# A change to a kernel

A Trainium2 kernel in Tile for eight cores. Each change is traced through the code before it is run; then its result is given, and at the end why.

## The inputs

From the reference program:

~~~python
kernel_name = 'mk_prb_d1_jaxref_r8_2254c7'
~~~

The reference program's inputs, by name, type and shape, before any split over the cores:

~~~text
L0_attn_x: bfloat16 [2, 1024, 512]
L0_attn_wq_a: bfloat16 [192, 512]
L0_attn_q_norm_w: bfloat16 [192]
L0_attn_wq_b: bfloat16 [6144, 192]
L0_attn_wkv_a: bfloat16 [128, 512]
L0_attn_kv_norm_w: bfloat16 [64]
L0_attn_wkv_b: bfloat16 [8192, 64]
L0_attn_wo: bfloat16 [512, 4096]
L0_ffn_w12: bfloat16 [1024, 512]
L0_ffn_b12: bfloat16 [1024]
L0_ffn_w3: bfloat16 [512, 512]
L0_ffn_b3: bfloat16 [512]
~~~

## The kernel

This version passes the check below.

~~~python
from collections import deque
import numpy as np
import ml_dtypes
import concourse.bass as bass
from concourse import mybir
BF = mybir.dt.bfloat16
F16 = mybir.dt.float16
F32 = mybir.dt.float32
AF = mybir.ActivationFunctionType
ALU = mybir.AluOpType
ET = mybir.EngineType
G8 = [list(range(8))]
C8 = ("core_a", "core_b", "hbm")
def input_shard_spec():
    return {
        "L0_attn_x": ("core_a", None, None),
        "L0_attn_wq_b": (C8, None),
        "L0_attn_wkv_b": (C8, None),
        "L0_attn_wo": (None, C8),
        "L0_ffn_w12": (C8, None),
        "L0_ffn_w3": (C8, None),
    }
def _tables():
    bf = ml_dtypes.bfloat16
    ident = np.eye(128, dtype=np.float32)
    perm = np.zeros((128, 128), np.float32)
    for hh in range(2):
        for i in range(32):
            for two in range(2):
                perm[hh * 64 + 2 * i + two, hh * 64 + two * 32 + i] = 1
    swap = np.zeros((128, 128), np.float32)
    swap[np.arange(128) ^ 32, np.arange(128)] = 1
    const = np.concatenate([ident, perm, swap], axis=1).astype(bf)
    freqs = (1.0 / 10000.0 ** (np.arange(0, 64, 2, dtype=np.float32) / np.float32(64))).astype(np.float32)
    tabk = np.zeros((4, 128, 128), np.float32)
    tabq = np.zeros((4, 128, 512), np.float32)
    mask = np.zeros((4, 128, 128), np.float32)
    p = np.arange(128)
    for j in range(4):
        tok = 4 * np.arange(256) + j
        ang = (tok[None, :].astype(np.float32) * freqs[p % 32][:, None]).astype(np.float32)
        sign = np.where((p % 64) < 32, -1.0, 1.0)[:, None]
        tabq[j, :, 0:256] = np.cos(ang)
        tabq[j, :, 256:512] = np.sin(ang) * sign
        for i in range(2):
            t = (512 * i + 4 * p + j)[:, None].astype(np.float32)
            a = (t * freqs[None, :]).astype(np.float32)
            tabk[j, :, 32 * i:32 * i + 32] = np.cos(a)
            tabk[j, :, 64 + 32 * i:96 + 32 * i] = np.sin(a)
        key = 4 * (p % 32) + p // 32
        ok = (key[:, None] <= (4 * np.arange(32) + j)[None, :]).astype(np.float32)
        mask[j] = np.tile(ok, (1, 4))
    col = np.arange(1024)
    tok = 128 * (col // 128) + 4 * (col % 32) + (col % 128) // 32
    thr = np.zeros((4, 128, 32), np.float32)
    for j in range(4):
        thr[j] = 128 * (np.arange(32) % 8)[None, :] + (4 * (p % 32) + j)[:, None]
    return const, tabk, tabq.astype(np.float16), mask.astype(bf), tok.astype(np.float32)[None, :], thr
def kernel(tc, ins, outs):
    nc = tc.nc
    out = outs[0]
    x = ins["L0_attn_x"]
    const_np, tabk_np, tabq_np, mask_np, tok_np, thr_np = _tables()
    const_d = nc.inline_tensor(const_np, name="const_tab")
    tabk_d = nc.inline_tensor(tabk_np, name="ropek_tab")
    tabq_d = nc.inline_tensor(tabq_np, name="ropeq_tab")
    tok_d = nc.inline_tensor(tok_np, name="tok_tab")
    thr_d = nc.inline_tensor(thr_np, name="thr_tab")
    mask_d = nc.inline_tensor(mask_np, name="mask_tab")
    with (
        tc.sbuf_pool(name="sb", bufs=1) as sb,
        tc.sbuf_pool(name="wk", bufs=2) as wk,
        tc.sbuf_pool(name="pt", bufs=6) as pt,
        tc.psum_pool(name="ps", bufs=1) as ps,
    ):
        def S_tile(shape, dt, name):
            return ps.tile(shape, dt, tag="S", bufs=3, name=name)
        def M_tile(shape, dt, name):
            return ps.tile(shape, dt, tag="M", bufs=2, name=name)
        W1all = sb.tile([128, 2, 8, 512], BF, name="W1all")
        kall = sb.tile([128, 8, 256], BF, name="kall")
        fall = sb.tile([128, 8, 768], BF, name="fall")
        oall = sb.tile([128, 2, 8, 512], BF, name="oall")
        og = sb.tile([128, 8 * 1026], BF, name="og")
        ogr = sb.tile([128, 8, 1024], BF, name="redo_og")
        def row(ap):
            return ap.rearrange("j p f -> p (j f)")
        cst = sb.tile([128, 384], BF, name="cst")
        wqn = sb.tile([128, 4, 192], BF, name="wqn")
        wkvb = sb.tile([128, 8, 64], BF, name="wkvb")
        wqp = sb.tile([64, 4, 192], BF, name="wqp")
        wkva = sb.tile([128, 512], BF, name="wkva")
        wqa = sb.tile([96, 2, 512], BF, name="wqa")
        w12 = sb.tile([128, 512], BF, name="w12")
        w3 = sb.tile([64, 512], BF, name="w3")
        xq = sb.tile([128, 2, 512], BF, name="xq")
        tabk = sb.tile([128, 128], F32, name="tabk")
        tabq = sb.tile([128, 512], F16, name="tabq")
        mask = sb.tile([128, 128], BF, name="mask")
        wo = sb.tile([128, 4, 512], BF, name="wo")
        kvw = sb.tile([128, 64], BF, name="kvw")
        b3 = sb.tile([128, 512], BF, name="b3")
        qnw_b = sb.tile([96, 2], BF, name="qnw_b")
        b12_b = sb.tile([128, 8], BF, name="b12_b")
        wqb = ins["L0_attn_wq_b"].rearrange("(h d) k -> d h k", h=4)
        man = tc.manual_schedule(engines={ET.PE, ET.Activation, ET.DVE, ET.Pool, ET.SP})
        col = tc.collective(replica_groups=G8, shared_outs=[W1all[:], kall[:], fall[:], oall[:], og[:], ogr[:]], sems=10, stream="w")
        ident, perm_p, perm_s = cst[:, 0:128], cst[:, 128:256], cst[:, 256:384]
        epsq = sb.tile([128, 2], F32, name="epsq")
        wd = sb.tile([128, 512], BF, name="wd")
        Cv = sb.tile([128, 8, 65], BF, name="Cv")
        def rstd_of(dst, var, eps, mul, n):
            t = wk.tile([128, n], F32, tag="rs_t", name="rs_t")
            nc.scalar.activation(out=t[:], in_=var, func=AF.Ln, scale=mul, bias=epsq[:, eps:eps + 1])
            nc.scalar.activation(out=dst, in_=t[:], func=AF.Exp, scale=-0.5)
        with man, col as cc:
            j_sp = nc.sync.partition_id() % 4
            b_dve = nc.vector.partition_id() // 4
            nc.gpsimd.memset(wd[:], 0.0)
            nc.gpsimd.memset(epsq[:, 0:1], 1e-5)
            nc.gpsimd.memset(epsq[:, 1:2], 1e-6)
            nc.gpsimd.memset(Cv[:, :, 64:65], 1.0)
            xs = x[0].rearrange("(i p j) h -> p i j h", p=128, j=4)
            nc.scalar.dma_start(out=cst[:], in_=const_d[:, :])
            nc.scalar.dma_start(out=wkva[:], in_=ins["L0_attn_wkv_a"][:, :])
            nc.scalar.dma_start(out=wqn[:], in_=wqb[0:128])
            nc.sync.dma_start(out=xq[:], in_=xs[:, :, bass.ds(j_sp, 1), :].rearrange("p i j h -> p i (j h)"))
            nc.scalar.dma_start(out=wkvb[:], in_=ins["L0_attn_wkv_b"].rearrange("(h d) c -> d h c", d=128))
            nc.scalar.preload_act_table_set("natural_log_exp_and_others")
            nc.sync.dma_start(out=wqa[:], in_=ins["L0_attn_wq_a"].rearrange("(k p) h -> p k h", p=96))
            nc.sync.dma_start(out=wqp[:], in_=wqb[128:192])
            nc.sync.dma_start(out=tabk[:], in_=row(tabk_d[bass.ds(j_sp, 1), :, :]))
            nc.sync.dma_start(out=kvw[:], in_=ins["L0_attn_kv_norm_w"].rearrange("(o c) -> o c", o=1).to_broadcast([128, 64]))
            nc.sync.dma_start(out=qnw_b[:], in_=ins["L0_attn_q_norm_w"].rearrange("(k p) -> p k", p=96))
            nc.sync.dma_start(out=tabq[:], in_=row(tabq_d[bass.ds(j_sp, 1), :, :]))
            nc.sync.dma_start(out=mask[:], in_=row(mask_d[bass.ds(j_sp, 1), :, :]))
            nc.sync.dma_start(out=w12[:], in_=ins["L0_ffn_w12"][:, :])
            nc.sync.dma_start(out=w3[:], in_=ins["L0_ffn_w3"][:, :])
            def late_loads():
                nc.vector.tensor_copy(out=wo[0:1, 0, 0:1], in_=kpay[0:1, 0:1])
                nc.sync.dma_start(out=wo[:], in_=ins["L0_attn_wo"].rearrange("(n p) d -> p n d", p=128))
                nc.sync.dma_start(out=b12_b[:], in_=ins["L0_ffn_b12"].rearrange("(r p) -> p r", p=128))
                nc.sync.dma_start(out=b3[:], in_=ins["L0_ffn_b3"].rearrange("(o c) -> o c", o=1).to_broadcast([128, 512]))
            s_w1, s_k, s_f, s_o, s_g = cc.sems[0:2], cc.sems[2], cc.sems[3], cc.sems[4:6], cc.sems[6:10]
            def send(dst, src, sem):
                inc = cc.remote_dma_broadcast_einops(dst, src, remote_sem=sem, repeat="R p f -> S p R f")
                cc.wait_inc(sem, inc, acquire=[dst])
            def bank(tag, shape, dt, name):
                return ps.tile(shape, dt, tag=tag, bufs=1, name=name)
            wps = bank("pv1", [128, 512], F32, "wps")
            def spin(n, w=512):
                for _ in range(n):
                    nc.tensor.matmul(wps[:, 0:w], wd[:, 0:128], wd[:, 0:w], start=True, stop=True)
            spin(6)
            wkvaT = sb.tile([128, 4, 128], BF, name="wkvaT")
            pst = S_tile([128, 4, 128], BF, "wkvaT_ps")
            for kc in range(4):
                nc.tensor.transpose(pst[:, kc, :], wkva[:, 128 * kc:128 * kc + 128], ident)
            nc.scalar.copy(out=wkvaT[:], in_=pst[:])
            st = sb.tile([128, 2, 6], F32, name="st")
            mv = sb.tile([128, 2, 2], F32, name="mv")
            for i in range(2):
                nc.vector.bn_stats(out=st[:, i, :], in_=xq[:, i, :])
                nc.vector.bn_aggr(out=mv[:, i, :], in_=st[:, i, :])
            rs = sb.tile([128, 2], F32, name="rs")
            rstd_of(rs[:], mv[:, :, 1], 0, 1.0, 2)
            xn = sb.tile([128, 2, 512], BF, name="xn")
            for i in range(2):
                nc.vector.tensor_scalar(out=xn[:, i, :], in0=xq[:, i, :], scalar1=mv[:, i, 0:1], scalar2=rs[:, i:i + 1],
                                        op0=ALU.subtract, op1=ALU.mult)
            W1 = sb.tile([96, 2, 2, 2, 128], BF, name="W1")
            spin(3)
            wqaT = sb.tile([128, 4, 192], BF, name="wqaT")
            pst = bank("acc", [128, 4, 192], BF, "wqaT_ps")
            qcps = S_tile([96, 2, 2, 2, 64], F32, "qc_ps")
            for p in range(2):
                for kh in range(2):
                    for hh in range(2):
                        h = 2 * p + hh
                        nc.tensor.matmul(qcps[:, p, kh, 1 - hh, :], wqn[:, h, 96 * kh:96 * kh + 96], wkvb[:, 2 * h, :],
                                         start=True, stop=True)
            spin(2, 256)
            for kc in range(4):
                for kh in range(2):
                    nc.tensor.transpose(pst[:, kc, 96 * kh:96 * kh + 96], wqa[:, kh, 128 * kc:128 * kc + 128], ident[0:96, 0:96])
            nc.scalar.copy(out=wqaT[:], in_=pst[:])
            peps = S_tile([96, 2, 2, 2, 64], BF, "pe_ps")
            for h in range(4):
                for kh in range(2):
                    nc.tensor.transpose(peps[:, h // 2, kh, h % 2, :], wqp[:, h, 96 * kh:96 * kh + 96], perm_p[0:64, 0:64])
            def w1_send(p):
                send(W1all[0:96, p], W1[:, p].rearrange("a t k c -> a (t k c)"), s_w1[p])
            xT = sb.tile([128, 4, 256], BF, name="xT")
            for i in range(2):
                px = M_tile([128, 4, 128], BF, "xT_ps")
                for kc in range(4):
                    nc.tensor.transpose(px[:, kc, :], xn[:, i, 128 * kc:128 * kc + 128], ident)
                if i == 0:
                    nc.scalar.copy(out=xT[:, :, 0:128], in_=px[:])
                else:
                    nc.vector.tensor_copy(out=xT[:, :, 128:256], in_=px[:])
            nc.scalar.copy(out=W1[:, :, 0].rearrange("a p k c -> a p (k c)"), in_=qcps[:].rearrange("a p k h c -> a p (k h c)"))
            nc.vector.tensor_copy(out=W1[:, 0, 1], in_=peps[:, 0].rearrange("a k h c -> a k (h c)"))
            w1_send(0)
            kvps = bank("pv0", [128, 2, 128], F32, "kv_ps")
            spin(2)
            for i in range(2):
                for kc in range(4):
                    nc.tensor.matmul(kvps[:, i, :], xT[:, kc, 128 * i:128 * i + 128], wkvaT[:, kc, :], start=kc == 0, stop=kc == 3)
            qaps = S_tile([128, 2, 192], F32, "qa_ps")
            for i in range(2):
                for kc in range(4):
                    nc.tensor.matmul(qaps[:, i, :], xT[:, kc, 128 * i:128 * i + 128], wqaT[:, kc, :], start=kc == 0, stop=kc == 3)
            spin(3)
            ssq = sb.tile([128, 2], F32, name="kssq")
            junk = sb.tile([128, 192], F32, name="junk")
            for i in range(2):
                nc.scalar.activation(out=junk[:, 0:64], in_=kvps[:, i, 0:64], func=AF.Square, accum_out=ssq[:, i:i + 1])
            kcat = sb.tile([128, 2, 128], BF, name="kcat")
            kpay = sb.tile([128, 256], BF, name="kpay")
            pe = kvps[:, :, 64:128].rearrange("p i (f two) -> p two i f", two=2)
            ck = tabk[:, 0:64].rearrange("p (i f) -> p i f", i=2)
            sk = tabk[:, 64:128].rearrange("p (i f) -> p i f", i=2)
            rt = sb.tile([128, 4, 2, 32], F32, name="rt")
            nc.vector.tensor_tensor(out=rt[:, 0], in0=pe[:, 0], in1=ck, op=ALU.mult)
            nc.vector.tensor_tensor(out=rt[:, 1], in0=pe[:, 1], in1=sk, op=ALU.mult)
            krs = sb.tile([128, 2], F32, name="krs")
            rstd_of(krs[:], ssq[:], 1, 1.0 / 64, 2)
            qssq = sb.tile([128, 2], F32, name="qssq")
            for i in range(2):
                nc.scalar.activation(out=junk[:], in_=qaps[:, i, :], func=AF.Square, accum_out=qssq[:, i:i + 1])
            qrs = sb.tile([128, 2], F32, name="qrs")
            rstd_of(qrs[:], qssq[:], 1, 1.0 / 192, 2)
            nc.vector.tensor_tensor(out=rt[:, 2], in0=pe[:, 0], in1=sk, op=ALU.mult)
            nc.vector.tensor_tensor(out=rt[:, 3], in0=pe[:, 1], in1=ck, op=ALU.mult)
            nc.vector.tensor_tensor(out=kcat[:, :, 0:32], in0=rt[:, 0], in1=rt[:, 1], op=ALU.subtract)
            nc.vector.tensor_tensor(out=kcat[:, :, 32:64], in0=rt[:, 2], in1=rt[:, 3], op=ALU.add)
            kTps = S_tile([128, 256], BF, "kT_ps")
            for i in range(2):
                nc.vector.scalar_tensor_tensor(out=kcat[:, i, 64:128], in0=kvps[:, i, 0:64], scalar=krs[:, i:i + 1], in1=kvw[:],
                                               op0=ALU.mult, op1=ALU.mult)
            for i in range(2):
                nc.tensor.transpose(kTps[:, 128 * i:128 * i + 128], kcat[:, i, :], ident)
            nc.scalar.preload_act_table_set("exp_and_others")
            nc.vector.tensor_copy(out=kpay[:], in_=kTps[:])
            send(kall[:], kpay[:], s_k)
            qan = sb.tile([128, 2, 192], BF, name="qan")
            for i in range(2):
                nc.vector.tensor_scalar(out=qan[:, i, :], in0=qaps[:, i, :], scalar1=qrs[:, i:i + 1], scalar2=None, op0=ALU.mult)
            qnw = sb.tile([96, 2], F32, name="qnw")
            nc.vector.tensor_copy(out=qnw[:], in_=qnw_b[:])
            qaT = sb.tile([96, 2, 256], BF, name="qaT")
            qTps = [S_tile([96, 256], BF, f"qT_ps{kh}") for kh in range(2)]
            for kh in range(2):
                for i in range(2):
                    nc.tensor.transpose(qTps[kh][:, 128 * i:128 * i + 128], qan[:, i, 96 * kh:96 * kh + 96], ident)
            fpay = sb.tile([128, 768], BF, name="fpay")
            pst = bank("acc", [128, 768], BF, "f_ps")
            for kc in range(4):
                nc.tensor.transpose(pst[:, 128 * kc:128 * kc + 128], w12[:, 128 * kc:128 * kc + 128], ident)
            for mc in range(4):
                nc.tensor.transpose(pst[:, 512 + 64 * mc:576 + 64 * mc], w3[:, 128 * mc:128 * mc + 128], ident[0:64, 0:64])
            nc.vector.tensor_scalar(out=qaT[:, 0, :], in0=qTps[0][:], scalar1=qnw[:, 0:1], scalar2=None, op0=ALU.mult)
            nc.scalar.activation(out=qaT[:, 1, :], in_=qTps[1][:], func=AF.Copy, scale=qnw[:, 1:2])
            nc.vector.tensor_copy(out=W1[:, 1, 1], in_=peps[:, 1].rearrange("a k h c -> a k (h c)"))
            w1_send(1)
            late_loads()
            nc.scalar.copy(out=fpay[:], in_=pst[:])
            send(fall[:], fpay[:], s_f)
            QA_all = sb.tile([128, 4, 8, 4, 32], BF, name="QA_all")
            QB_all = sb.tile([128, 4, 8, 4, 32], BF, name="QB_all")
            QAs = [QA_all[:, sp] for sp in range(4)]
            QBs = [QB_all[:, sp] for sp in range(4)]
            cosq = tabq[:, 0:256].unsqueeze(1).to_broadcast([128, 2, 256])
            sinq = tabq[:, 256:512].unsqueeze(1).to_broadcast([128, 2, 256])
            raws, sws = [], []
            def qp_mm(sp, half, ty, alloc):
                p, u = sp // 2, sp % 2
                pq = alloc([128, 2, 256], F32, f"q{ty}_ps")
                for rr in range(2):
                    r = 4 * u + 2 * half + rr
                    for kh in range(2):
                        nc.tensor.matmul(pq[:, rr, :], W1all[0:96, p, r, ty * 256 + kh * 128:ty * 256 + kh * 128 + 128],
                                         qaT[:, kh, :], start=kh == 0, stop=kh == 1)
                return pq
            def qv(t, lo, half):
                return t[lo:lo + 64, :, 2 * half:2 * half + 2, :].rearrange("p g h m -> p h g m")
            def sv(t, lo):
                return t[lo:lo + 64].rearrange("p h (g m) -> p h g m", m=32)
            def qc_evict(sp, half, pqc):
                nc.scalar.copy(out=qv(QBs[sp], 0, half), in_=sv(pqc, 0))
                if sp == 0:
                    nc.scalar.copy(out=qv(QAs[sp], 64, half), in_=sv(pqc, 64))
                else:
                    nc.vector.tensor_copy(out=qv(QAs[sp], 64, half), in_=sv(pqc, 64))
            def rope_cos(raw, eng):
                t1 = wk.tile([128, 2, 256], BF, tag="t1", bufs=6, name="t1")
                eng.tensor_tensor(out=t1[:], in0=raw[:], in1=cosq, op=ALU.mult)
                return t1
            def rope(sp, half, t1, swp):
                t2 = wk.tile([128, 2, 256], BF, tag="t2", name="t2")
                nc.vector.tensor_tensor(out=t2[:], in0=swp, in1=sinq, op=ALU.mult)
                nc.vector.tensor_tensor(out=qv(QAs[sp], 0, half), in0=sv(t1, 0), in1=sv(t2, 0), op=ALU.add)
                nc.gpsimd.tensor_tensor(out=qv(QBs[sp], 64, half), in0=sv(t1, 64), in1=sv(t2, 64), op=ALU.add)
            def qproj_pe(sp, half, pq=None):
                if pq is None:
                    pq = qp_mm(sp, half, 1, E_tile)
                raw = wk.tile([128, 2, 256], BF, tag="raw", bufs=6, name="raw")
                swp = wk.tile([128, 2, 256], BF, tag="swp", bufs=6, name="swp")
                if half:
                    nc.vector.tensor_copy(out=raw[:], in_=pq[:])
                else:
                    nc.scalar.copy(out=raw[:], in_=pq[:])
                for a in range(4):
                    b = a ^ 1
                    nc.sync.dma_start(out=swp[32 * a:32 * a + 32], in_=raw[32 * b:32 * b + 32])
                t1 = rope_cos(raw, nc.gpsimd)
                unfinished.add((sp, half))
                def finish():
                    unfinished.discard((sp, half))
                    rope(sp, half, t1, swp[:])
                push(0, finish, at=now[0] + 7)
            def qproj_c(sp, half, pq=None):
                qc_evict(sp, half, pq or qp_mm(sp, half, 0, E_tile))
            fillers = deque()
            now = [0]
            unfinished = set()
            def push(cost, fn, *args, at=0, ready=lambda: True):
                fillers.append((at, cost, lambda: fn(*args), ready))
            def next_filler(step, credit):
                for f in fillers:
                    if f[0] <= step and (f[1] == 0 or credit > 0) and f[3]():
                        fillers.remove(f)
                        return f
                return None
            n_early = [0]
            def E_tile(shape, dt, name):
                n_early[0] += 1
                if n_early[0] % 3 == 0 and now[0] < 24:
                    return bank("acc", shape, dt, name)
                return M_tile(shape, dt, name)
            def send_o(p):
                send(oall[:, p], opay[:, p, :], s_o[p])
            KA = sb.tile([128, 8, 4, 32], BF, name="KA")
            KB = sb.tile([128, 8, 4, 32], BF, name="KB")
            def k_select(K, flip):
                for lo, hi in (((0, 128),) if not flip else ((0, 64), (64, 128))):
                    src = (lo + 64 * flip) % 128
                    nc.vector.tensor_copy(out=K[lo:hi].rearrange("p k j m -> p j k m"),
                                          in_=kall[src:src + hi - lo, bass.ds(b_dve * 4, 4), :].rearrange("p j (k m) -> p j k m", m=32))
            pqs = {}
            def swapped(half):
                sws.append(bank(("pv0", "acc")[half], [128, 512], F32, "sw_ps"))
                nc.tensor.matmul(sws[half][:], perm_s, raws[half][:].rearrange("p r f -> p (r f)"), start=True, stop=True)
            for half in range(2):
                pqs[half] = qp_mm(0, half, 1, M_tile)
            for half in range(2):
                raws.append(wk.tile([128, 2, 256], BF, tag="raw", bufs=6, name="raw"))
                nc.scalar.copy(out=raws[half][:], in_=pqs[half][:])
            swapped(0)
            pqs[2] = qp_mm(0, 0, 0, S_tile)
            swapped(1)
            pqs[3] = qp_mm(0, 1, 0, S_tile)
            k_select(KA, 0)
            for half in range(2):
                qc_evict(0, half, pqs[2 + half])
            t1s = [rope_cos(raws[half], nc.vector) for half in range(2)]
            for half in range(2):
                rope(0, half, t1s[half], sws[half][:].rearrange("p (r f) -> p r f", r=2))
            k_select(KB, 1)
            pq1 = [qp_mm(1, half, 1, M_tile) for half in range(2)]
            pq1.append(qp_mm(1, 0, 0, lambda sh, dt, nm: bank("pv1", sh, dt, nm)))
            KAf = KA[:].rearrange("p k j m -> p k (j m)")
            KBf = KB[:].rearrange("p k j m -> p k (j m)")
            def values():
                cps = bank("acc", [128, 8, 64], BF, "c_ps")
                for k in range(8):
                    nc.tensor.transpose(cps[:, k, :], KBf[0:64, k, :], ident[0:64, 0:64])
                nc.vector.tensor_copy(out=Cv[:, :, 0:64], in_=cps[:])
            woT = sb.tile([128, 4, 512], BF, name="woT")
            opay = sb.tile([128, 2, 512], BF, name="opay")
            def wo_trans(hp):
                pst = E_tile([128, 2, 512], BF, "wo_ps")
                for hh in range(2):
                    h = 2 * hp + hh
                    for nb in range(4):
                        nc.tensor.transpose(pst[:, hh, 128 * nb:128 * nb + 128], wo[:, nb, 128 * h:128 * h + 128], ident)
                nc.vector.tensor_copy(out=woT[:, 2 * hp:2 * hp + 2, :], in_=pst[:])
            def wo_absorb(p):
                pso = E_tile([128, 512], F32, "ov_ps")
                for hh in range(2):
                    h = 2 * p + hh
                    nc.tensor.matmul(pso[64 * hh:64 * hh + 64, :], wkvb[:, 2 * h + 1, :], woT[:, h, :], start=True, stop=True)
                nc.vector.tensor_copy(out=opay[:, p, :], in_=pso[:])
                send_o(p)
            b12 = sb.tile([128, 8], F32, name="b12")
            b12h = sb.tile([128, 8], F32, name="b12h")
            xb = sb.tile([128, 2, 512], F32, name="xb")
            x4 = sb.tile([128, 4, 256], BF, name="x4")
            osb = sb.tile([128, 1026], BF, name="osb")
            rall = sb.tile([128, 2, 8, 4], F32, name="rall")
            scale = 1.0 / float(np.sqrt(np.float32(192.0)))
            def small_prep():
                nc.gpsimd.tensor_copy(out=b12[:], in_=b12_b[:])
                nc.gpsimd.tensor_scalar(out=b12h[:], in0=b12_b[:], scalar1=0.5, scalar2=None, op0=ALU.mult)
                for i in range(2):
                    nc.gpsimd.tensor_tensor(out=xb[:, i, :], in0=xq[:, i, :], in1=b3[:], op=ALU.add)
            def ffn1(m):
                pf = M_tile([128, 2, 256], F32, "f12_ps")
                for t in range(2):
                    for kc in range(4):
                        nc.tensor.matmul(pf[:, t, :], fall[:, 4 * t + m, 128 * kc:128 * kc + 128], xT[:, kc, :],
                                         start=kc == 0, stop=kc == 3)
                th = wk.tile([128, 256], F32, tag="th", name="th")
                a = wk.tile([128, 256], F32, tag="fa", name="fa")
                v = wk.tile([128, 256], F32, tag="fv", name="fv")
                nc.scalar.activation(out=th[:], in_=pf[:, 0, :], func=AF.Tanh, scale=0.5, bias=b12h[:, m:m + 1])
                nc.vector.tensor_scalar(out=a[:], in0=pf[:, 0, :], scalar1=b12[:, m:m + 1], scalar2=0.5, op0=ALU.add, op1=ALU.mult)
                nc.vector.scalar_tensor_tensor(out=v[:], in0=pf[:, 1, :], scalar=b12[:, 4 + m:5 + m], in1=a[:], op0=ALU.add, op1=ALU.mult)
                nc.gpsimd.tensor_tensor(out=th[:], in0=th[:], in1=v[:], op=ALU.mult)
                nc.gpsimd.tensor_tensor(out=x4[:, m, :], in0=th[:], in1=v[:], op=ALU.add)
            accs = {}
            def halves(tb):
                return [(0, 512)] if tb == 1 else [(0, 256), (256, 512)]
            def ffn2(tb):
                accs[tb] = [ps.tile([128, hi - lo], F32, tag=("acc", "M")[n], bufs=n + 1, name=f"acc{tb}{n}")
                            for n, (lo, hi) in enumerate(halves(tb))]
                for mc in range(4):
                    for n, (lo, hi) in enumerate(halves(tb)):
                        nc.tensor.matmul(accs[tb][n][:], x4[:, mc, 128 * tb:128 * tb + 128],
                                         fall[:, lo // 64:hi // 64, 512 + 64 * mc:576 + 64 * mc],
                                         start=mc == 0, stop=False, skip_group_check=True)
            OTs, done, shipped = {}, {0: [], 1: []}, []
            def otrans(tb, sp, On):
                tp = M_tile([128, 4, 128], BF, "oT_ps")
                for g in range(4):
                    nc.tensor.transpose(tp[:, g, :], On[:, g, :], ident)
                OT = wk.tile([128, 4, 4, 32], BF, tag="OT", bufs=5, name="OT")
                nc.vector.tensor_copy(out=OT[:], in_=tp[:].rearrange("p g (h m) -> p h g m", h=4))
                OTs[tb, sp] = OT
                push(1050, oproj, tb, sp, at=now[0] + 2, ready=lambda: tb in accs)
            def oproj(tb, sp):
                p, u = sp // 2, sp % 2
                OT = OTs[tb, sp]
                for n, (lo, hi) in enumerate(halves(tb)):
                    for h in range(4):
                        nc.tensor.matmul(accs[tb][n][:], OT[:, h].rearrange("p g m -> p (g m)"), oall[:, p, 4 * u + h, lo:hi],
                                         start=False, stop=len(done[tb]) == 3 and h == 3, skip_group_check=True)
                done[tb].append(sp)
                if len(done[tb]) == 4:
                    push(0, ship, tb)
            ov = out.rearrange("b (i p j) h -> i p b j h", p=128, j=4)
            def ship(tb):
                for n, (lo, hi) in enumerate(halves(tb)):
                    w = hi - lo
                    base = 512 * (1 - tb) + lo
                    pw = w + 2 * n
                    part = osb[:, base:base + pw]
                    got = og[:, 8 * base:8 * (base + pw)].rearrange("p (r f) -> p r f", r=8)
                    nc.vector.tensor_tensor(out=part[:, 0:w], in0=accs[tb][n][:], in1=xb[:, tb, lo:hi], op=ALU.add)
                    send(got, part, s_g[2 * (1 - tb) + n - (1 - tb)])
                    for b in range(2):
                        eng = nc.scalar if b and tb == 0 else nc.sync
                        eng.dma_start(out=ov[tb][:, b, :, lo:hi], in_=got[:, 4 * b:4 * b + 4, 0:w])
                shipped.append(tb)
            def check_rows():
                ok = wk.tile([128, 64], F32, tag="ok", name="ok")
                rflat = rall[:].rearrange("p a b c -> p (a b c)")
                nc.vector.tensor_scalar(out=ok[:], in0=rflat, scalar1=1e-30, scalar2=None, op0=ALU.is_ge)
                nc.vector.scalar_tensor_tensor(out=ok[:], in0=rflat, scalar=1e25, in1=ok[:], op0=ALU.is_le, op1=ALU.mult)
                nc.vector.tensor_reduce(out=osb[:, 1024:1025], in_=ok[:], axis=mybir.AxisListType.X, op=ALU.min)
                nc.vector.memset(osb[:, 1025:1026], 0.0)
            def redo_flag():
                got = og[:, 8 * 768:8 * 1026].rearrange("p (r f) -> p r f", r=8)
                lo = sb.tile([128, 2], BF, name="lo")
                nc.vector.tensor_reduce(out=lo[:, 0:1], in_=got[:, :, 256], axis=mybir.AxisListType.X, op=ALU.min)
                fp = S_tile([1, 1], F32, "flag_ps")
                nc.tensor.matmul(fp[:], lo[:, 0:1], Cv[:, 0, 64:65], start=True, stop=True)
                flag = sb.tile([1, 1], mybir.dt.int32, name="flag")
                nc.vector.tensor_scalar(out=flag[:], in0=fp[:], scalar1=127.5, scalar2=None, op0=ALU.is_lt)
                return nc.values_load(flag[0:1, 0:1], min_val=0, max_val=1)
            def redo_with_row_max():
                tok = sb.tile([128, 1024], F32, name="tok")
                thr = sb.tile([128, 32], F32, name="thr")
                nc.sync.dma_start(out=tok[:], in_=tok_d[:, :].to_broadcast([128, 1024]))
                nc.sync.dma_start(out=thr[:], in_=row(thr_d[bass.ds(j_sp, 1), :, :]))
                OT_all = W1all[:, 0].rearrange("p r (a f) -> p (r a) f", f=128)
                Pm = W1all[:, 1, 0:2, :].rearrange("p r f -> p (r f)")
                PT = W1all[:, 1, 2:4, :].rearrange("p r (a f) -> p (r a) f", f=128)
                qt = [sb.tile([128, 128], BF, name=f"redo_q{s}") for s in range(2)]
                sm = sb.tile([128, 1024], F32, name="redo_s")
                Onr = sb.tile([128, 128], BF, name="redo_on")
                col = sb.tile([128, 4], F32, name="redo_col")
                with tc.For_i(0, 32, 1) as it:
                    for s in range(2):
                        Qf = (QA_all, QB_all)[s][:].rearrange("p a g h m -> p (a g) (h m)")
                        nc.vector.tensor_copy(out=qt[s][:], in_=Qf[:, bass.ds(it, 1), :].rearrange("p o f -> p (o f)"))
                        nc.vector.tensor_scalar(out=sm[:], in0=tok[:], scalar1=thr[:, bass.ds(it, 1)], scalar2=-3e38,
                                                op0=ALU.is_gt, op1=ALU.mult)
                        for hf in range(2):
                            sp_ = S_tile([128, 512], F32, "rs_ps")
                            nc.tensor.matmul(sp_[:], qt[s][:], (KAf, KBf)[s][:, 4 * hf:4 * hf + 4, :], start=True, stop=True)
                            part = sm[:, 512 * hf:512 * hf + 512]
                            nc.vector.tensor_tensor(out=part, in0=sp_[:], in1=part, op=ALU.add)
                        nc.vector.tensor_reduce(out=col[:, 0:1], in_=sm[:], axis=mybir.AxisListType.X, op=ALU.max)
                        nc.vector.tensor_scalar(out=col[:, 1:2], in0=col[:, 0:1], scalar1=-scale, scalar2=None, op0=ALU.mult)
                        nc.scalar.activation(out=Pm, in_=sm[:], func=AF.Exp, scale=scale, bias=col[:, 1:2],
                                             accum_out=col[:, 2:3])
                        tp = M_tile([128, 8, 128], BF, "rt_ps")
                        for k in range(8):
                            nc.tensor.transpose(tp[:, k, :], Pm[:, 128 * k:128 * k + 128], ident)
                        nc.vector.tensor_copy(out=PT, in_=tp[:])
                        po = bank("pv0", [128, 64], F32, "ro_ps")
                        for k in range(8):
                            nc.tensor.matmul(po[:], PT[:, k, :], Cv[:, k, 0:64], start=k == 0, stop=k == 7)
                        nc.vector.reciprocal(out=col[:, 3:4], in_=col[:, 2:3])
                        nc.vector.tensor_scalar(out=Onr[:, 64 * s:64 * s + 64], in0=po[:], scalar1=col[:, 3:4], scalar2=None,
                                                op0=ALU.mult)
                    to = bank("pv1", [128, 128], BF, "rot_ps")
                    nc.tensor.transpose(to[:], Onr[:], ident)
                    nc.vector.tensor_copy(out=OT_all[:, bass.ds(it, 1), :].rearrange("p o f -> p (o f)"), in_=to[:])
                osr = sb.tile([128, 1024], BF, name="redo_os")
                OTv = OT_all.rearrange("p (a g) (h m) -> p a g h m", a=4, h=4)
                for tb in range(2):
                    acc = bank("acc", [128, 512], F32, "ra_ps")
                    for mc in range(4):
                        nc.tensor.matmul(acc[:], x4[:, mc, 128 * tb:128 * tb + 128], fall[:, :, 512 + 64 * mc:576 + 64 * mc],
                                         start=mc == 0, stop=False)
                    for sp in range(4):
                        for h in range(4):
                            OTc = wk.tile([128, 4, 32], BF, tag="OTc", name="OTc")
                            nc.vector.tensor_copy(out=OTc[:], in_=OTv[:, sp, 4 * tb:4 * tb + 4, h, :])
                            nc.tensor.matmul(acc[:], OTc[:].rearrange("p g m -> p (g m)"), oall[:, sp // 2, 4 * (sp % 2) + h, :],
                                             start=False, stop=sp == 3 and h == 3)
                    nc.vector.tensor_tensor(out=osr[:, 512 * tb:512 * tb + 512], in0=acc[:], in1=xb[:, tb, :], op=ALU.add)
                send(ogr[:], osr[:], s_g[3])
                for tb in range(2):
                    for b in range(2):
                        nc.sync.dma_start(out=ov[tb][:, b], in_=ogr[:, 4 * b:4 * b + 4, 512 * tb:512 * tb + 512])
            def chunk_list(tb):
                o = 4 * tb
                diag = [[(s, o + g, o + g) for g in range(4)] for s in (0, 1)]
                row = [[[(s, k, o + g) for g in range(4)] for k in range(o)] for s in (0, 1)]
                misc = [[(s, o, o + 1), (s, o, o + 2), (s, o, o + 3), (s, o + 2, o + 3)] for s in (0, 1)]
                mix = [(s, o + 1, o + g) for s in (0, 1) for g in (2, 3)]
                if not tb:
                    return [diag[0], misc[0], mix, diag[1], misc[1]], [1, 2, 0, 3, 4]
                ch = [diag[0], row[0][0], row[0][1], diag[1], row[1][0], row[1][1], mix, row[0][2], row[1][2],
                      misc[0], row[0][3], misc[1], row[1][3]]
                return ch, [1, 2, 4, 5, 6, 7, 8, 9, 10, 0, 11, 12, 3]
            steps, pvseq = [], []
            for tb in (1, 0):
                for sp in range(4):
                    ch, order = chunk_list(tb)
                    first = len(steps)
                    steps += [(tb, sp, c, ch[c]) for c in range(len(ch))]
                    pvseq += [first + c for c in order]
            Ptiles, pvt, Ons, masks = {}, {}, {}, deque()
            def emit_S(n):
                tb, sp, c, ch = steps[n]
                Q = (QAs[sp], QBs[sp])
                sps = S_tile([128, 512], F32, "s_ps")
                i = 0
                while i < 4:
                    e = i
                    while e < 3 and ch[e + 1][:2] == ch[i][:2] and ch[e + 1][2] == ch[e][2] + 1:
                        e += 1
                    s, k, g0 = ch[i]
                    w = e - i + 1
                    nc.tensor.matmul(sps[:, 128 * i:128 * (i + w)], (KAf, KBf)[s][:, k, :],
                                     Q[s][:, g0:g0 + w].rearrange("p g h m -> p (g h m)"), start=True, stop=True)
                    i = e + 1
                P = pt.tile([128, 4, 128], BF, tag="Pd" if c in (0, 3) else "P", bufs=5 if c in (0, 3) else 6, name="P")
                nc.scalar.activation(out=P[:].rearrange("p u f -> p (u f)"), in_=sps[:], func=AF.Exp, scale=scale)
                if c in (0, 3):
                    masks.append((n + 2, P))
                Ptiles[n] = P
            def emit_PV(n):
                tb, sp, c, ch = steps[n]
                if (tb, sp) not in pvt:
                    pvt[tb, sp] = [ps.tile([128, 512], F32, tag=f"pv{s}", bufs=1, name=f"pv{s}") for s in range(2)]
                    pvt[tb, sp].append([0, 0])
                total = sum(1 for t in steps if t[0] == tb and t[1] == sp for (s, k, g) in t[3] if s == 0)
                P = Ptiles.pop(n)
                for i, (s, k, g) in enumerate(ch):
                    cnt = pvt[tb, sp][2]
                    gg = g % 4
                    nc.tensor.matmul(pvt[tb, sp][s][:, gg * 65:gg * 65 + 65], P[:, i, :], Cv[:, k, :],
                                     start=cnt[s] == 0, stop=cnt[s] == total - 1, skip_group_check=True)
                    cnt[s] += 1
                    if cnt[s] == total:
                        if (tb, sp) not in Ons:
                            Ons[tb, sp] = wk.tile([128, 4, 128], BF, tag="On", name="On")
                        On = Ons[tb, sp]
                        pvv = pvt[tb, sp][s][:, 0:260].rearrange("p (g c) -> p g c", c=65)
                        rv = rall[:, tb, 2 * sp + s, :]
                        nc.vector.reciprocal(out=rv, in_=pvv[:, :, 64])
                        if tb == 0 and sp == 3 and s == 0:
                            for g in range(4):
                                nc.scalar.activation(out=On[:, g, 0:64], in_=pvv[:, g, 0:64], func=AF.Copy, scale=rv[:, g:g + 1])
                        else:
                            nc.vector.tensor_tensor(out=On[:, :, 64 * s:64 * s + 64], in0=pvv[:, :, 0:64],
                                                    in1=rv.unsqueeze(2).to_broadcast([128, 4, 64]), op=ALU.mult)
                        if cnt[1 - s] == total:
                            if tb == 0 and sp == 3:
                                check_rows()
                            after_set(tb, sp, On)
            def after_set(tb, sp, On):
                push(300, otrans, tb, sp, On, at=now[0] + 2)
                if tb == 1 and sp == 1:
                    push(1050, ffn2, 1, at=now[0] + 7)
                if tb == 1 and sp == 3:
                    push(1050, ffn2, 0, ready=lambda: 1 in shipped)
            push(0, values, at=2)
            for half in range(2):
                qproj_pe(1, half, pq1[half])
            qproj_c(1, 0, pq1[2])
            for sp in (1, 2, 3):
                for half in range(2):
                    if sp > 1:
                        push(530, qproj_pe, sp, half)
                    if sp > 1 or half:
                        push(530, qproj_c, sp, half)
                if sp == 1:
                    push(530, wo_trans, 0, at=14)
                    push(530, wo_trans, 1, at=16)
                    push(530, wo_absorb, 0, at=19)
                    push(530, wo_absorb, 1, at=21)
                    push(0, small_prep)
            for m in range(4):
                push(1050, ffn1, m, at=14)
            credit = -1200
            n_steps = len(steps)
            for i in range(n_steps + 4):
                now[0] = i
                if i < n_steps:
                    assert not any(q[0] == steps[i][1] for q in unfinished)
                    emit_S(i)
                if i >= 4:
                    emit_PV(pvseq[i - 4])
                if masks and masks[0][0] <= i:
                    P = masks.popleft()[1]
                    nc.vector.tensor_tensor(out=P[:], in0=P[:], in1=mask[:].unsqueeze(1).to_broadcast([128, 4, 128]), op=ALU.mult)
                credit = min(credit + 400, 900)
                while i <= n_steps:
                    f = next_filler(i, credit)
                    if f is None:
                        break
                    credit -= f[1]
                    f[2]()
            while fillers:
                next_filler(1 << 20, 1)[2]()
            redo = redo_flag()
            with tc.If(redo):
                redo_with_row_max()
~~~

## The check

Each version is built for the chip and then run in the instruction-level simulator with its race detector on. The run must end, and the outputs must be finite and agree with the reference within bounds. A version can fail by a data race, a semaphore race, a deadlock, NaN or inf, wrong values, a read of memory that it has not written, or a refusal by the build. The simulator fills memory that was never written with NaN and refuses most reads of bytes that still belong to an earlier tile. Tile gives a tile its slot at its first write; tiles of one tag take their slots in the order in which the code first writes them, while other ready work may be reordered; a deadlock over slots is found when the kernel is built.

## Change 1, to the kernel above

~~~diff
--- before.py
+++ after.py
@@ -311,9 +311,10 @@
                     nc.vector.tensor_copy(out=raw[:], in_=pq[:])
                 else:
                     nc.scalar.copy(out=raw[:], in_=pq[:])
-                for a in range(4):
-                    b = a ^ 1
-                    nc.sync.dma_start(out=swp[32 * a:32 * a + 32], in_=raw[32 * b:32 * b + 32])
+                rv = raw[:].rearrange("(a two q) r f -> two a q (r f)", two=2, q=32)
+                wv = swp[:].rearrange("(a two q) r f -> two a q (r f)", two=2, q=32)
+                for two in range(2):
+                    nc.sync.dma_start(out=wv[two], in_=rv[1 - two])
                 t1 = rope_cos(raw, nc.gpsimd)
                 unfinished.add((sp, half))
                 def finish():
~~~

### Trace

1. There is one hunk, in `qproj_pe`. It removes four DMAs on the SP queue, `swp[32 * a:32 * a + 32]` from `raw[32 * b:32 * b + 32]` with `b = a ^ 1`. It adds the views `rv` and `wv` and two DMAs on the same queue. Buffers: tags `raw` and `swp`, 6 slots each, [128, 2, 256] BF, 1024 bytes per partition. No PSUM bank, explicit semaphore, tag or tile shape changes.

2. Logical mapping. 128 = a·two·q with two=2 and q=32, so a=2. Partition p = 64a + 32·two + q. `wv[0]` names partitions 0-31 and 64-95, and `rv[1]` names 32-63 and 96-127. `wv[1]` and `rv[0]` are the reverse. The old loop sent block 1 to 0, 0 to 1, 3 to 2 and 2 to 3. Read as a flat index, the new pair gives the same permutation, so the intended mathematics is unchanged.

3. Names. Inside `emit_PV` there is another `rv = rall[...]`; both are locals of different functions, so neither replaces the other. `two` is a plain loop integer, and `pe` uses a string axis of that name only. Closed by scope.

4. Shape and legality of the views. `(r f)` merges 2×256 elements that are adjacent, giving 512 elements in one run. Each side is [2, 32, 512] in BF with no cast, so SP may issue it. Element counts: 2·32·512 = 32768 per DMA, and two of them make 65536 = 128·512. Descriptors number 64 runs of 1024 bytes per side, far below 65,535 per engine.

5. Form of the pattern. In units of elements, `wv[0]` is [[64 rows, 2], [1 row, 32], [1, 512]] with a row of 512. Can the first two dims fuse into one partition dim? Here the steps are 64 rows and 1 row, and the two dims stay apart. The partition is therefore split over dim 0 (step 64) and dim 1 (step one row).

6. Does a DMA follow such a pattern? The Trainium skill's DMA page, in its rules for kernel authors, says that an SBUF-side pattern whose non-leading dim steps whole partitions builds and runs but mis-addresses: the partition comes from dim 0 alone and later steps are applied inside that partition's row. Its exemption is for a destination walked through a DGE shape register; these views are static Python views.

7. Run by that rule, two=0: the destination starts at partition 0, and dim 0 gives partitions 0 and 64 only. Dim 1 walks 32 steps of 1024 bytes, 32 KiB along the row, while `swp` owns 1024 bytes there. The source uses partitions 32 and 96 and also runs 32 KiB, past its 1024 bytes of `raw`. two=1: destination partitions 32 and 96, source 0 and 64. So 4 partitions of `swp` receive data, and 124 of 128 receive none.

8. Who reads the rest? `rope(sp, half, t1, swp[:])` runs `nc.vector.tensor_tensor(out=t2[:], in0=swp, in1=sinq, op=ALU.mult)` over all 128 partitions. No other line writes these `swp` tiles, and sp=0 uses `sws` in PSUM instead. On the first trip, (1, 0), the slot is fresh, so partitions 1-31 hold unwritten bytes. The source side already reads beyond `raw`, into neighbouring slots or tiles. On the last trip, (3, 1), the same holds.

9. Does the order of accesses change otherwise? `raw` is written by ACT (half 0) or DVE (half 1), read by the DMAs and by `rope_cos` on Pool; `swp` is read by the `finish` filler at `now[0] + 7`. As named by the views, the two DMAs together cover the same partitions as the four, so Tile has the same named producers. Slots: six `qproj_pe` calls use six `swp` slots, while `raw` has eight tiles in six slots, as before.

10. Speed only: the slowest dim is 2, so k is 2 engines per DMA rather than 16. Completion still needs the full 16, so this harms time and not values.

11. Weighing. The mapping of step 2 is right if the address is flat; steps 6-8 say that the DMA does not take it so. Whether the simulator walks the pattern flat or as the chip does, the printed lines do not show, which leaves a real chance of a pass. By the stated rule, the first thing met is the source read running beyond `raw` in its partition, followed with certainty by the read of unwritten `swp` partitions. Wrong values come after that. The forecast is a read of unwritten or foreign bytes.

Verdict before the run: it reads memory that it has not written, or goes out of bounds (chance of passing: 33 in 100).

### Result

The version read memory that it had not written, or went out of bounds.

~~~text
concourse.bass_interp.WorkerFailure: Worker process crashed during simulation: 1 (exit code 1), 2 (exit code 1), 3 (exit code 1), 4 (exit code 1), 5 (exit code 1), 6 (exit code 1), 7 (exit code 1), 8 (exit code 1)
Worker 1 raised ValueError: raw_403: access pattern [[32768, 2], [1, 16384]] at element offset 16384, with 2-byte elements, spans bytes [0, 32768) of each partition, counted from the tensor's first byte there, but the tensor's bytes there are [0, 1024). On trn2 a run past the end does not wrap into the next partition: it lands on whatever is allocated after the tensor in the same one. Keep the access inside the tensor, or allocate one tensor that covers the whole range
(The other workers' errors are in this exception's `raised`, and on stderr.)
~~~

## Trying a fix

Steps 6 and 7 found it: [[32768, 2], [1, 16384]] at offset 16384 is `rv[1]`, whose 32 partition steps of 512 became a 16384-element run, 32768 bytes in a 1024-byte row of `raw`. Each DMA needs its partitions in dim 0; three such DMAs still beat four.

~~~diff
--- before.py
+++ after.py
@@ -314,6 +314,7 @@
                 rv = raw[:].rearrange("(a two q) r f -> two a q (r f)", two=2, q=32)
                 wv = swp[:].rearrange("(a two q) r f -> two a q (r f)", two=2, q=32)
-                for two in range(2):
-                    nc.sync.dma_start(out=wv[two], in_=rv[1 - two])
+                nc.sync.dma_start(out=swp[0:96], in_=raw[32:128])
+                for a in range(2):
+                    nc.sync.dma_start(out=wv[1, a], in_=rv[0, a])
                 t1 = rope_cos(raw, nc.gpsimd)
                 unfinished.add((sp, half))
~~~

The first DMA sets partitions 0-31 and 64-95 correctly and puts a wrong block in 32-63. The next writes 32-63 from 0-31, the last 96-127 from 64-95. Every side steps one row in dim 0 and stays inside 1024 bytes. The new risk is the double write of 32-63, which Tile must order by the completion of the first DMA; indexing two axes of a split partition view is a smaller one. Chance of passing: 91 in 100.

The patched version passed the check.

The run confirms the addressing and Tile's order for the double write; the patched version was not run on a chip. The patch cures the fault. Three DMAs replace the original four, so part of the change, its count of two, is given up, as is the overlap of the first two: the DMA that writes partitions 32-63 must wait for the one that first fills them with `raw` partitions 64-95. Three is fewer than four in number only; neither run shown measures whether three take less time.

## Why change 1 failed

The Trainium skill's DMA page gives the rule: an SBUF operand takes its partition from dim 0 alone, and later steps run on in that partition's row. Before the change, `swp[32 * a:32 * a + 32]` and `raw[32 * b:32 * b + 32]` each had one partition dim. The page reports such split patterns building and running on trn2 while the data lands in unrelated SBUF bytes.

The trace in hindsight. Steps 5 to 7 decided it: dims that do not fuse, the partition rule, and 32 KiB against 1024 bytes. The source `raw` was met first, as step 11 ranked it.

The count in step 9, "`raw` has eight tiles in six slots, as before", holds: the prologue makes two under tag `raw` and `qproj_pe` is called six times.

Step 4's "64 runs of 1024 bytes per side" is the flat reading. The message prints the source with `q` fused into the row, as two long runs instead. This does not change the verdict.

The result settles step 11's doubt whether the simulator walks the pattern flat: it does not. The read of unwritten `swp` partitions in step 8 is not what the message reports. The patched version has no such gap, since its three DMAs cover all 128 partitions.

To carry over. When several SBUF DMAs are merged through a `rearrange`, write out the resulting [step, count] list: if a dim after the first steps whole rows of the tile, or is already fused with the elements of a row into a run longer than that row, as in the message, the DMA runs along each partition that dim 0 names, past the tile's end. The exemption is the one in step 6, a destination walked through a DGE shape register.
